# A change to a kernel

A Trainium2 kernel in raw Bass. Each change is traced through the code before it is run; then its result is given, and at the end why.

## The inputs

The reference program's inputs, by name, type and shape:

~~~text
x: float32 [4, 256, 256]
ctx_512: float32 [4, 256, 64]
L0_attn_W_DKV_w: float32 [64, 256]
L0_attn_W_DKV_b: float32 [64]
L0_attn_W_UK_w: float32 [2048, 64]
L0_attn_W_UK_b: float32 [2048]
L0_attn_W_UV_w: float32 [2048, 64]
L0_attn_W_UV_b: float32 [2048]
L0_attn_W_KR_w: float32 [64, 128]
L0_attn_W_KR_b: float32 [64]
L0_attn_W_DQ_w: float32 [192, 256]
L0_attn_W_DQ_b: float32 [192]
L0_attn_W_UQ_w: float32 [2048, 192]
L0_attn_W_UQ_b: float32 [2048]
L0_attn_W_QR_w: float32 [64, 128]
L0_attn_W_QR_b: float32 [64]
L0_attn_W_O_w: float32 [256, 2048]
L0_attn_W_O_b: float32 [256]
L0_xattn_W_k: float32 [64, 64]
L0_xattn_b_k: float32 [64]
L0_xattn_ln_gamma: float32 [256]
L0_xattn_ln_beta: float32 [256]
L0_ffn_w_router: float32 [256]
L0_ffn_wq: float32 [256, 2048]
L0_ffn_bq: float32 [2048]
L0_ffn_wk: float32 [256, 1024]
L0_ffn_bk: float32 [1024]
L0_ffn_wv: float32 [256, 1024]
L0_ffn_bv: float32 [1024]
L0_ffn_wo: float32 [2048, 256]
L0_ffn_w_gate: float32 [256, 1024]
L0_ffn_w_up: float32 [256, 1024]
L0_ffn_w_down: float32 [1024, 256]
L0_ffn_ln1_w: float32 [256]
L0_ffn_ln2_w: float32 [256]
L1_attn_w_qkv: float32 [768, 256]
L1_attn_b_qkv: float32 [768]
L1_attn_w_out: float32 [256, 256]
L1_attn_b_out: float32 [256]
L1_xattn_Wq: float32 [256, 256]
L1_xattn_Wkv_expand: float32 [512, 64]
L1_xattn_Wout: float32 [256, 256]
L1_ffn_gate_weight: float32 [28, 256]
L1_ffn_w_gate: float32 [28, 256, 176]
L1_ffn_w_up: float32 [28, 256, 176]
L1_ffn_w_down: float32 [28, 176, 256]
~~~

## The kernel

This version passes the check below. Parts that the changes do not touch are left out, as marked.

~~~python
from contextlib import ExitStack
import numpy as np
import concourse.bass as bass
from concourse import mybir
F32 = mybir.dt.float32
BF16 = mybir.dt.bfloat16
F32R = mybir.dt.float32r
ALU = mybir.AluOpType
ACT = mybir.ActivationFunctionType
X = mybir.AxisListType.X
NEG = -1.0e30
NCH = 39
class Queue:
# ... lines 14 to 20 left out
    def wait(self, toks):
# ... lines 22 to 25 left out
        for s, v in need.values():
            self.seen[s.name] = v
            self.ops.append(lambda e, s=s, v=v: e.wait_ge(s, v))
    def add(self, fn, toks=(), inc=True):
        self.wait(toks)
# ... lines 31 to 33 left out
        if inc:
            self.n += 1
            self.ops.append(lambda e, fn=fn: fn(e).then_inc(self.sem, 1))
# ... lines 37 to 45 left out
class DmaSem:
# ... lines 47 to 49 left out
    def load(self, q, out, in_, toks=()):
        q.wait(toks)
        self.n += 16
        q.ops.append(lambda e: e.dma_start(out, in_).then_inc(self.sem, 16))
        return (self.sem, self.n)
    def all(self):
        return (self.sem, self.n)
def tt(q, out, a, b, op, w=()):
    return q.add(lambda e: e.tensor_tensor(out, a, b, op), w)
def tsc(q, out, a, s1, s2, op0, op1=None, w=()):
    if op1 is None:
        return q.add(lambda e: e.tensor_scalar(out, a, s1, None, op0), w)
    return q.add(lambda e: e.tensor_scalar(out, a, s1, s2, op0, op1), w)
def stt(q, out, a, s, b, op0, op1, w=()):
    return q.add(lambda e: e.scalar_tensor_tensor(out=out, in0=a, scalar=s, in1=b, op0=op0, op1=op1), w)
def red(q, out, a, op, w=()):
    return q.add(lambda e: e.tensor_reduce(out, a, X, op), w)
def cp(q, out, a, w=()):
    return q.add(lambda e: e.tensor_copy(out, a), w)
def rec(q, out, a, w=()):
    return q.add(lambda e: e.reciprocal(out, a), w)
def act(q, out, a, func, w=(), bias=0.0, scale=1.0, accum=None):
    if accum is not None:
        return q.add(lambda e: e.activation(out, a, func, bias=bias, scale=scale, accum_out=accum), w)
    return q.add(lambda e: e.activation(out, a, func, bias=bias, scale=scale), w)
def acopy(q, out, a, w=()):
    return q.add(lambda e: e.activation(out, a, ACT.Copy), w)
def mm(q, out, l, r, start, stop, w=(), inc=False):
    q.k += l.dtype == F32
    return q.add(lambda e: e.matmul(out, l, r, start=start, stop=stop, skip_group_check=True), w, inc)
def tr(q, out, a, ident, w=(), inc=False):
    return q.add(lambda e: e.transpose(out, a, ident), w, inc)
def program(nc, D, out, debug=None):
    ctx = ExitStack()
    with ctx:
        def sb(name, shape, dt=F32):
            return ctx.enter_context(nc.sbuf_tensor(name, shape, dt))
        def sem(name):
            return ctx.enter_context(nc.semaphore(name))
        PE, V, A, G, SP = [Queue(sem("q_" + n), n == "pool") for n in ("pe", "dve", "act", "pool", "sp")]
        B = [ctx.enter_context(nc.psum_tensor(f"B{i}", [128, 512], F32)) for i in range(8)]
        free = [[] for _ in range(8)]
        x = sb("x", [128, 8, 256])
        xh = sb("xh", [128, 8, 256])
        xT = sb("xT", [128, 2, 1024])
        ctxT = sb("ctxT", [65, 1024])
        ident = sb("ident", [128, 128])
        utri = sb("utri", [128, 128])
        iota1 = sb("iota1", [128, 128])
        identb = sb("identb", [128, 128], BF16)
# ... lines 100 to 106 left out
        R1 = sb("R1", [128, 9248])
        R2 = sb("R2", [128, 13120])
        def view(R, off, *shape, parts=128):
            n = int(np.prod(shape))
            v = R[0:parts, off:off + n]
            if len(shape) == 2:
                v = v.rearrange("p (a b) -> p a b", b=shape[1])
            elif len(shape) == 3:
                v = v.rearrange("p (a b c) -> p a b c", b=shape[1], c=shape[2])
            return v
# ... lines 117 to 125 left out
        def load(group, out_, name, q=None, w=(), src=lambda d: d):
            if group not in dsems:
                dsems[group] = DmaSem(sem("d_" + group))
            return dsems[group].load(q or SP, out_, src(D[name]), w)
        def got(group):
            return dsems[group].all()
        def mark(name):
            MARKS.append((name, {"pe": PE.k, "dve": V.k}))
        def dump(n):
            mark(f"stage {n}")
            if debug:
# ... lines 137 to 139 left out
                t = dsems["dbg"].load(SP, D["dbg"][n], x[:, :, :], toks)
                V.wait([t])
        def barrier():
            toks = [q.now() for q in (PE, V, A, G)]
            for q in (PE, V, A, G, SP):
                q.wait(toks)
# ... lines 146 to 156 left out
        gb = sb("gb", [128, 2, 256])
# ... lines 158 to 173 left out
        load("k", gb[:, :, :], "gb", A)
        load("k", wrb[:, :], "wrb", A)
        load("k", utri[:, :], "utri", A)
        load("k", iota1[:, :], "iota1", A)
# ... lines 178 to 183 stand in the diff
        rope = sb("rope", [128, 2, 128])
        load("f", fgu[:, :, :], "fgu")
        load("f", fwd[:, :, :], "fwd")
        load("f", rope[:, :, :], "rope")
        load("f", bqkv[:, :], "bqkv")
        fg = fgu[:, :, :].rearrange("p a b -> p (a b)")
        w1q = fg[:, 0:1536].rearrange("p (a b) -> p a b", a=2)
        b1q = fg[:, 1536:2304]
        w1o = fg[:, 2304:2816].rearrange("p (a b) -> p a b", a=2)
        b1o = fg[:, 2816:3072]
        xq = sb("xq", [128, 2, 4, 128])
        xk = sb("xk", [64, 4, 128])
        xv = fg[0:64, 3584:3840]
        xo = fg[:, 3072:3584].rearrange("p (a b) -> p a b", a=2)
        gt = sb("gt", [128, 2, 28])
        selm = bqkv[0:84, 0:NCH * 64].bitcast(BF16)
# ... lines 200 to 206 left out
        def ln(t, w, eps=1e-5):
            a = V.add(lambda e: e.bn_stats(st[:, t, :], x[:, t, :]), w)
            a = V.add(lambda e: e.bn_aggr(mv[:, t, :], st[:, t, :]), [a])
            a = tsc(V, rs[:, t:t + 1], mv[:, t, 1:2], eps, None, ALU.add, w=[a])
            a = tt(G, rs[:, t:t + 1], rs[:, t:t + 1], mh[:, 0:1], ALU.pow, [a, t_mh])
            return tsc(V, xh[:, t, :], x[:, t, :], mv[:, t, 0:1], rs[:, t:t + 1], ALU.subtract, ALU.mult, [a])
        def lnx(tiles, w):
            for t in tiles:
                a = V.add(lambda e, t=t: e.bn_stats(st[:, t, :], x[:, t, :]), w)
                a = V.add(lambda e, t=t: e.bn_aggr(mv[:, t, :], st[:, t, :]), [a])
                a = tsc(V, rs[:, t:t + 1], mv[:, t, 1:2], 1e-5, None, ALU.add, w=[a])
                rs_t[t] = tt(G, rs[:, t:t + 1], rs[:, t:t + 1], mh[:, 0:1], ALU.pow, [a, t_mh])
            yield
            for t in tiles:
                xh_t[t] = tsc(V, xh[:, t, :], x[:, t, :], mv[:, t, 0:1], rs[:, t:t + 1], ALU.subtract, ALU.mult, [rs_t[t]])
            yield
        rs_t, xh_t = {}, {}
        def xpose(t, w, bank, eng=None):
# ... lines 225 to 235 left out
        c2 = Carve(R2, 13120)
# ... lines 237 to 252 left out
        O = [c3(2, 128) for _ in range(2)]
# ... lines 254 to 264 left out
        SA = float(128) ** -0.5
# ... lines 266 to 401 left out
        for _ in latents(0, [0, 1, 2, 3, 4, 5]):
# ... lines 403 to 418 left out
        for _ in offsets(0, 3):
# ... lines 420 to 503 left out
        def OP(j):
# ... lines 505 to 512 left out
            if p == 7:
                xv_ = x[:, 2 * b:2 * b + 2, :]
# ... lines 515 to 520 left out
        def tick(n=1):
            for _ in range(n):
                while more and next(more[0], "end") == "end":
                    more.pop(0)
        QP(0)
# ... lines 526 to 541 stand in the diff
                OP(j - 4)
                if (j - 4) % 8 == 7:
                    more.append(x0((j - 4) // 8))
            tick()
# ... lines 546 to 550 left out
        c2 = Carve(R2, 13120)
# ... lines 552 to 588 left out
        a2 = mm(PE, B[2][:, 4:8], ones[:, :], mT[:, 0, :], False, True, (), True)
# ... lines 590 to 603 left out
        free[3], free[4] = [t_x], [t_cs]
# ... lines 605 to 607 left out
        for hf in range(2):
# ... lines 609 to 642 left out
        for i, (eng, h0, nh) in enumerate(((V, 16, 4), (G, 20, 4), (V, 0, 4), (G, 4, 4), (V, 8, 4), (V, 12, 4))):
# ... lines 644 to 656 left out
        qk_t = {}
        for i, h0 in enumerate([16, 20, 0, 4, 8, 12]):
# ... lines 659 to 665 left out
        SF = float(128) ** -0.5
# ... lines 667 to 710 left out
        for hf in range(2):
# ... lines 712 to 721 left out
            th = view(R2, 4096 + hf * 512, 512)
# ... lines 723 to 727 left out
        for nm, dst in (("w1q", w1q), ("b1q", b1q), ("w1o", w1o), ("b1o", b1o), ("xv", xv), ("xo", xo)):
# ... lines 729 to 731 left out
        a2 = tt(V, xs1, xs1, xs, ALU.subtract, [t_h, t_x1])
        a = tt(V, xs1, B[6][:, 0:256], xs1, ALU.add, [a, a2])
        a = tsc(V, xs1, xs1, sm[:, 2:3], None, ALU.mult, w=[a, t_gate])
        for b in range(4):
            bk = (0, 2)[b % 2]
            for c in range(2):
                a2 = mm(PE, B[bk][:, c * 256:c * 256 + 256], SelT[:, 2 * b + c, :], xs1, True, True,
                        [a, t_selT] + free[bk], c == 1)
            xv_ = x[:, 2 * b:2 * b + 2, :]
# ... lines 741 to 746 left out
        def over_r1(name, *shape):
            nonlocal r1_at
            t = nc.alloc_sbuf_tensor_at(name, [128, *shape], F32R, offset=r1_at)
# ... lines 750 to 757 stand in the diff
        ul_ = [over_r1(f"ul{i}", 512) for i in range(2)]
        dh_ = [over_r1(f"dh{i}", 256) for i in range(4)]
        dl_ = [over_r1(f"dl{i}", 256) for i in range(4)]
        c2 = Carve(R2, 13120)
# ... lines 762 to 767 stand in the diff
        Sx = [sT(256) for _ in range(2)]
        oa = [sT(256) for _ in range(2)]
        ms = [c2(16) for _ in range(2)]
        oaT = [c2(2, 128) for _ in range(2)]
# ... lines 772 to 858 stand in the diff
                z_t[b] = zsem[b].load(SP, zin[b % 2], src, [w_t[t - 1], w_t[t]] + ([zt_t[b - 2]] if b >= 2 else []))
        def l1a_out(b):
            for q in range(2):
# ... lines 862 to 870 left out
                op_t[q] = m
                m = tt(V, x[:, t, :], B[1][:, 256:512], x[:, t, :], ALU.add, [m])
                free[1] = [m]
# ... lines 874 to 892 stand in the diff
        kT_ = [c2(4, 256) for _ in range(2)]
# ... lines 894 to 906 stand in the diff
        t_ng = G.add(lambda e: e.tensor_copy(negx3[:, 2, :], negm[:, 0, :]))
        negx = negx3[:, :, :]
        pre = {}
        last_S, last_PV, ox_t, on_t, ot_t = {}, {}, {}, {}, {}
# ... lines 911 to 957 stand in the diff
            mm(PE, B[bk][:, 0:384], identb[:, :], negx, True, False, pre[b] + free[bk] + [t_ng])
            mm(PE, B[bk][:, 0:128], Q[:, 0:128], Kk[:, 0:128], False, True)
            a = mm(PE, B[bk][:, 128:384], Q[:, 128:256], Kk[:, 0:256], False, True, (), True)
            last_S[b] = a
# ... lines 962 to 968 left out
            a = act(A, Px[m][:, 1:3, :].rearrange("p a b -> p (a b)"), B[bk][:, 128:384], ACT.Exp, (),
                    bias=mxx[m][:, 3:4], scale=SX)
            free[bk] = [a]
            xP[i] = a
# ... lines 973 to 1057 stand in the diff
        m8b = [c2(8) for _ in range(2)]
# ... lines 1059 to 1121 stand in the diff
        usp, dsp, g_t, h_t, hrd, hp_t, up_pe = {}, {}, {}, {}, {}, {}, {}
        LAG = 2
        def fetch(n):
            if n < len(steps):
                ring_t[n] = rd[n % NR].load(SP, ring[n % NR], D["wmo"][steps[n][1], :, :], ring_free[n % NR])
# ... lines 1127 to 1133 stand in the diff
                a = acopy(A, dh_[d][:, :], r[:, 512:768], [hrd[n - 4]] if n >= 4 else [])
                b = tt(G, dl_[d][:, :], r[:, 512:768], dh_[d][:, :], ALU.subtract, [a])
                dsp[n] = [a, b]
                ring_free[n % NR] = [b]
                fetch(n + NR)
        def three(out_, lh, ll, rh, rl, start, stop, w, inc=False):
            mm(PE, out_, lh, rh, start, False, w)
            mm(PE, out_, lh, rl, False, False)
            return mm(PE, out_, ll, rh, False, stop, (), inc)
        def moe_up(n):
            hf, c = steps[n]
# ... lines 1145 to 1164 stand in the diff
            free[bk[2]] = [t1]
            m = n % 3
            w = [t1] + ([hrd[n - 3]] if n >= 3 else [])
            a1 = acopy(A, hh_[m][:, :], th, w)
            a2 = tt(G, hl_[m][:, :], th, hh_[m][:, :], ALU.subtract, [a1])
# ... lines 1170 to 1172 left out
        def moe_down(n):
            hf, c = steps[n]
# ... lines 1175 to 1178 left out
            for q in range(4):
                qs = slice(q * 128, q * 128 + 128)
                a = three(B[2 + q // 2][:, (q % 2) * 256:(q % 2) * 256 + 256], hh_[m][:, qs], hl_[m][:, qs],
# ... lines 1182 to 1188 stand in the diff
                    b = tt(V, xv_, B[2 + q][:, :].rearrange("p (q n) -> p q n", q=2), xv_, ALU.add, [a])
                    free[2 + q] = [b]
                    outs.append(dsems["out"].load(SP, D["outv"][:, t0:t0 + 2, :], xv_, [b]))
        def moe(hf):
            n0 = hf * NCH
# ... lines 1194 to 1200 stand in the diff
        dsems["out"] = DmaSem(sem("d_out"))
        for n in range(NR):
            fetch(n)
        def drive(main, side, ratio):
            due = 0.0
            for _ in main:
                due += ratio
                while side is not None and due >= 1.0:
                    due -= 1.0
                    if next(side, "end") == "end":
# ... lines 1211 to 1228 stand in the diff
        if debug:
            SP.wait([dsems["dbg"].all()])
        SP.wait([dsems["out"].all()])
        SP.wait([q.now() for q in (PE, V, A, G)])
# ... lines 1233 to 1269 left out
    hd = lambda w: w.reshape(16, 128, -1).transpose(1, 0, 2)
# ... lines 1271 to 1322 left out
def extra(nc, D, o):
    D["scr"] = nc.dram_tensor("scr", (4, 16, 256, 16), F32).ap()
    D["outv"] = o.rearrange("b (c p) n -> p (b c) n", p=128)
DEBUG = None
def kernel(**inputs):
# ... lines 1328 to 1331 left out
    for name, a in lay(inputs).items():
        arrays[f"in_{name}"] = a
        D[name] = nc.dram_tensor(f"in_{name}", a.shape, mybir.dt.from_np(a.dtype), kind="ExternalInput").ap()
    o = nc.dram_tensor("out_0", (4, 256, 256), F32, kind="ExternalOutput").ap()
    extra(nc, D, o)
    if DEBUG:
        D["dbg"] = nc.dram_tensor("dbg", (5, 128, 8, 256), F32, kind="ExternalOutput").ap()
# ... lines 1339 to 1343 left out
~~~

## The check

Each version is built for the chip and then run in the instruction-level simulator with its race detector on. The run must end, and the outputs must be finite and agree with the reference within bounds. A version can fail by a data race, a semaphore race, a deadlock, NaN or inf, wrong values, a read of memory that it has not written, or a refusal by the build. The simulator fills memory that was never written with NaN and refuses most reads of bytes that still belong to an earlier tile.

## Change 1, to the kernel above

~~~diff
--- before.py
+++ after.py
@@ -178,6 +178,7 @@
         load("kb", identb[:, :], "identb", A)
         load("kb", negm[:, :, :], "negm", A)
         bqkv = sb("bqkv", [128, 4096])
+        fwo_base = (nc.sbuf_base + 31) // 32 * 32
         fwo = sb("fwo", [128, 16, 256])
         fgu = sb("fgu", [128, 2, 2048])
         fwd = sb("fwd", [128, 8, 256])
@@ -526,16 +527,13 @@
         for j in range(NP + 4):
             if j < NP:
                 S(j)
-            tick()
             if 1 <= j <= NP:
                 T(j - 1)
-            tick()
             if j + 1 < NP:
                 QP(j + 1)
             tick()
             if 2 <= j <= NP + 1:
                 PV(j - 2)
-            tick()
             if 3 <= j <= NP + 2:
                 OTr(j - 3)
             if 4 <= j:
@@ -750,8 +748,10 @@
             r1_at += 4 * int(np.prod(shape))
             assert r1_at <= r1_base + 4 * 9248
             return t
-        xTh = over_r1("xTh", 2, 512)
-        xTl = over_r1("xTl", 2, 512)
+        xTh = [over_r1("xTh", 2, 512)]
+        xTl = [over_r1("xTl", 2, 512)]
+        xTh.append(nc.alloc_sbuf_tensor_at("xTh1", [128, 2, 512], F32R, offset=fwo_base))
+        xTl.append(nc.alloc_sbuf_tensor_at("xTl1", [128, 2, 512], F32R, offset=fwo_base + 4096))
         hh_ = [over_r1(f"hh{i}", 512) for i in range(3)]
         hl_ = [over_r1(f"hl{i}", 512) for i in range(3)]
         uh_ = [over_r1(f"uh{i}", 512) for i in range(2)]
@@ -762,6 +762,7 @@
         fwo_ = fwo[:, :, :].rearrange("p a b -> p (a b)")
         fwd_ = fwd[:, :, :].rearrange("p a b -> p (a b)")
         pr = fwo_
+        pr2 = view(R1, 2048, 4096)
         bq = Carve(bqkv, 4096, 2496)
         q1 = [bq(768) for _ in range(2)]
         sT = Carve(SelT[:, :, :].rearrange("p a b -> p (a b)"), 1024)
@@ -772,87 +773,53 @@
         zin = [c2(2, 256) for _ in range(2)]
         wsem = [DmaSem(sem(f"d_scrw{t}")) for t in range(8)]
         zsem = [DmaSem(sem(f"d_scrr{b}")) for b in range(4)]
-        w_t, z_t, zt_t, op_t, oT_t, l1_t, prr = {}, {}, {}, {}, {}, {}, {}
+        w_t, z_t, zt_t, op_t, oT_t, l1_t, prr, prr2, qk_t, m2_t = {}, {}, {}, {}, {}, {}, {}, {}, {}, {}
         V.wait([got("m")])
-        def l1a_proj(t):
-            a = ln(t, [])
-            a = xpose(t, [a], 0)
-            s = t % 2
+        def l1a_mm(t):
             xs_ = [xT[:, k, t * 128:t * 128 + 128] for k in range(2)]
             for k in range(2):
-                b = mm(PE, B[0][:, :], xs_[k], w1q[:, k, 0:512], k == 0, k == 1, [a, got("m")] + free[0], k == 1)
-            w = [l1_t[t - 2]] if t - 2 in l1_t else []
-            free[0] = [tt(V, q1[s][:, 0:512], B[0][:, :], b1q[:, 0:512], ALU.add, [b] + w)]
+                a = mm(PE, B[1][:, :], xs_[k], w1q[:, k, 0:512], k == 0, k == 1, [xt_t[t], got("m")] + free[1], k == 1)
             for k in range(2):
-                b = mm(PE, B[1][:, 0:256], xs_[k], w1q[:, k, 512:768], k == 0, k == 1, free[1], k == 1)
-            b = tt(V, q1[s][:, 512:768], B[1][:, 0:256], b1q[:, 512:768], ALU.add, [b])
-            free[1] = [b]
-            return b
-        def l1a_attn(t, pool, ready):
+                b = mm(PE, B[7][:, 0:256], xs_[k], w1q[:, k, 512:768], k == 0, k == 1, free[7], k == 1)
+            qk_t[t] = (a, b)
+        def l1a_add(t):
+            a, b = qk_t[t]
             s = t % 2
-            q3 = q1[s][:, 0:256].rearrange("p (h o d) -> p h o d", o=1, d=16)
-            k3 = q1[s][:, 256:512].rearrange("p (o g d) -> p o g d", o=1, d=16).to_broadcast([128, 4, 16, 16])
-            sh = [128, 4, 16, 16]
-            reds = []
-            engs = [G, V, G, V] if pool else [V] * 4
-            mt = []
-            for i in range(4):
-                pv4 = pr[:, i * 1024:(i + 1) * 1024].rearrange("p (h g d) -> p h g d", g=16, d=16)
-                mt.append(tt(engs[i], pv4, q3[:, 4 * i:4 * i + 4].to_broadcast(sh), k3, ALU.mult, [ready] + prr.get(i, [])))
-                if not pool:
-                    yield
-            for i in ((1, 3, 0, 2) if pool else range(4)):
-                pv4 = pr[:, i * 1024:(i + 1) * 1024].rearrange("p (h g d) -> p h g d", g=16, d=16)
-                Sv = Sx[s][:, i * 64:i * 64 + 64].rearrange("p (h g) -> p h g", g=16)
-                a = red(V, Sv, pv4, ALU.add, [mt[i]])
-                prr[i] = [a]
-                yield
+            w = m2_t.get(t - 2, [])
+            c = tt(V, q1[s][:, 0:512], B[1][:, :], b1q[:, 0:512], ALU.add, [a] + w)
+            free[1] = [c]
+            c = tt(V, q1[s][:, 512:768], B[7][:, 0:256], b1q[:, 512:768], ALU.add, [b])
+            free[7] = [c]
+            qk_t[t] = c
+        SH = [128, 4, 16, 16]
+        def m1(eng, t, i):
+            q3 = q1[t % 2][:, 0:256].rearrange("p (h o d) -> p h o d", o=1, d=16)
+            k3 = q1[t % 2][:, 256:512].rearrange("p (o g d) -> p o g d", o=1, d=16).to_broadcast(SH)
+            pv4 = pr[:, i * 1024:(i + 1) * 1024].rearrange("p (h g d) -> p h g d", g=16, d=16)
+            m1_t[i] = tt(eng, pv4, q3[:, 4 * i:4 * i + 4].to_broadcast(SH), k3, ALU.mult, [qk_t[t]] + prr.get(i, []))
+        m1_t = {}
+        def r1(t, i):
+            pv4 = pr[:, i * 1024:(i + 1) * 1024].rearrange("p (h g d) -> p h g d", g=16, d=16)
+            Sv = Sx[t % 2][:, i * 64:i * 64 + 64].rearrange("p (h g) -> p h g", g=16)
+            a = red(V, Sv, pv4, ALU.add, [m1_t[i]] + m2_t.get(t - 2, []))
+            prr[i] = [a]
+            return a
+        def smax1(t, a):
+            s = t % 2
             Sv = Sx[s].rearrange("p (h g) -> p h g", g=16)
             a = red(V, ms[s], Sv, ALU.max, [a])
-            msb = ms[s].rearrange("p (h o) -> p h o", o=1).to_broadcast([128, 16, 16])
-            a = tt(V, Sv, Sv, msb, ALU.subtract, [a])
-            a = act(A, Sx[s], Sx[s], ACT.Exp, [a], scale=1.0 / 16.0)
-            yield
+            a = tt(V, Sv, Sv, ms[s].rearrange("p (h o) -> p h o", o=1).to_broadcast([128, 16, 16]), ALU.subtract, [a])
+            return act(A, Sx[s], Sx[s], ACT.Exp, [a], scale=1.0 / 16.0)
+        def smax2(t, a):
+            s = t % 2
+            Sv = Sx[s].rearrange("p (h g) -> p h g", g=16)
             a = red(V, ms[s], Sv, ALU.add, [a])
             a = rec(V, ms[s], ms[s], [a])
-            a = tt(V, Sv, Sv, msb, ALU.mult, [a])
-            yield
-            tP = a
-            mt = []
-            if pool:
-                for i in range(4):
-                    Pg = Sx[s].rearrange("p (h g o) -> p g h o", g=16, o=1)[:, 4 * i:4 * i + 4].to_broadcast(sh)
-                    vg = q1[s][:, 512 + 64 * i:512 + 64 * i + 64].rearrange("p (g o d) -> p g o d", o=1, d=16).to_broadcast(sh)
-                    pv4 = pr[:, i * 1024:(i + 1) * 1024].rearrange("p (g h d) -> p g h d", h=16, d=16)
-                    mt.append(tt(engs[i], pv4, Pg, vg, ALU.mult, [tP] + prr[i]))
-                n = 0
-                for i in (1, 0, 3, 2):
-                    for g in range(4):
-                        a = mm(PE, B[0][:, 0:256], ident[:, :], pr[:, i * 1024 + g * 256:i * 1024 + g * 256 + 256],
-                               n == 0, n == 15, [mt[i]] + free[0], g == 3)
-                        n += 1
-                    prr[i] = [a]
-                a = acopy(A, oa[s], B[0][:, 0:256], [a] + ([oT_t[t - 2]] if t - 2 in oT_t else []))
-                free[0] = [a]
-                l1_t[t] = a
-                yield
-            else:
-                for i in range(4):
-                    P4 = Sx[s][:, i * 64:i * 64 + 64].rearrange("p (h o g) -> p h o g", o=1, g=16).to_broadcast(sh)
-                    vd = q1[s][:, 512:768].rearrange("p (o g d) -> p o d g", o=1, d=16).to_broadcast(sh)
-                    pv4 = pr[:, i * 1024:(i + 1) * 1024].rearrange("p (h d g) -> p h d g", g=16, d=16)
-                    mt.append(tt(V, pv4, P4, vd, ALU.mult, [tP] + prr[i]))
-                    yield
-                for i in range(4):
-                    pv4 = pr[:, i * 1024:(i + 1) * 1024].rearrange("p (h d g) -> p h d g", g=16, d=16)
-                    a = red(V, oa[s][:, i * 64:i * 64 + 64].rearrange("p (h d) -> p h d", d=16), pv4, ALU.add,
-                            [mt[i]] + ([oT_t[t - 2]] if t - 2 in oT_t else []))
-                    prr[i] = [a]
-                    yield
-                l1_t[t] = a
+            return tt(V, Sv, Sv, ms[s].rearrange("p (h o) -> p h o", o=1).to_broadcast([128, 16, 16]), ALU.mult, [a])
+        def to_scr(t, a):
             b, c = divmod(t, 2)
             dst = D["scr"][b, :, c * 128:c * 128 + 128, :].rearrange("h n d -> n h d")
-            w_t[t] = wsem[t].load(SP, dst, oa[s].rearrange("p (h d) -> p h d", d=16), [a])
+            w_t[t] = wsem[t].load(SP, dst, oa[t % 2].rearrange("p (h d) -> p h d", d=16), [a])
             oT_t[t] = w_t[t]
             if c == 1:
                 src = D["scr"][b].rearrange("(q h) (m l) d -> (h m) q (l d)", q=2, l=16)
@@ -874,19 +841,106 @@
                 x3_t[t] = tt(V, x[:, t, :], x[:, t, :], b1o, ALU.add, [m])
                 yield
         x3_t = {}
-        def l1a(tiles, pool):
-            ready = l1a_proj(tiles[0])
+        def l1a_three(tiles):
+            def m2(eng, t, i):
+                Pg = Sx[t % 2].rearrange("p (h g o) -> p g h o", g=16, o=1)[:, 4 * i:4 * i + 4].to_broadcast(SH)
+                vg = q1[t % 2][:, 512 + 64 * i:576 + 64 * i].rearrange("p (g o d) -> p g o d", o=1, d=16).to_broadcast(SH)
+                pv4 = pr2[:, i * 1024:(i + 1) * 1024].rearrange("p (g h d) -> p g h d", h=16, d=16)
+                return tt(eng, pv4, Pg, vg, ALU.mult, [p_t[t]] + prr2.get(i, []))
+            def sums(t, ii):
+                for i in ii:
+                    for g in range(4):
+                        a = mm(PE, B[0][:, 0:256], ident[:, :], pr2[:, i * 1024 + g * 256:i * 1024 + g * 256 + 256],
+                               i == 1 and g == 0, i == 2 and g == 3, [mt[t][i]] + free[0], g == 3)
+                    prr2[i] = [a]
+                if ii[-1] == 2:
+                    a = acopy(A, oa[t % 2], B[0][:, 0:256], [a] + ([oT_t[t - 2]] if t - 2 in oT_t else []))
+                    free[0] = [a]
+                    l1_t[t] = a
+                    to_scr(t, a)
+            p_t, mt = {}, {}
+            l1a_mm(tiles[0])
+            l1a_add(tiles[0])
+            yield
+            for i, e in ((0, G), (1, V), (2, G), (3, V)):
+                m1(e, tiles[0], i)
             yield
             for t in tiles:
-                nxt = ready
-                if t + 1 in tiles:
-                    nxt = l1a_proj(t + 1)
+                nx = t + 1 in tiles
+                r1(t, 1)
+                if nx:
+                    l1a_mm(t + 1)
+                yield
+                r1(t, 3)
+                if t - 1 in mt:
+                    sums(t - 1, (1, 3))
+                yield
+                if nx:
+                    l1a_add(t + 1)
+                r1(t, 0)
+                yield
+                a = r1(t, 2)
+                yield
+                a = smax1(t, a)
+                yield
+                if t - 1 in mt:
+                    sums(t - 1, (0, 2))
+                if nx:
+                    m1(G, t + 1, 0)
+                    m1(V, t + 1, 1)
                     yield
-                yield from l1a_attn(t, pool, ready)
-                ready = nxt
+                    m1(G, t + 1, 2)
+                    m1(V, t + 1, 3)
+                    yield
+                p_t[t] = smax2(t, a)
+                yield
+                mt[t] = {}
+                for i, j in ((1, 0), (3, 2)):
+                    mt[t][i] = m2(V, t, i)
+                    mt[t][j] = m2(G, t, j)
+                    yield
+                m2_t[t] = list(mt[t].values())
                 if t % 2 == 0 and t != tiles[0]:
                     yield from l1a_out(t // 2 - 1)
-            for _ in range(3):
+            t = tiles[-1]
+            sums(t, (1, 3))
+            yield
+            sums(t, (0, 2))
+            for _ in range(5):
+                yield
+            yield from l1a_out(t // 2)
+        def l1a_one(tiles):
+            l1a_mm(tiles[0])
+            l1a_add(tiles[0])
+            yield
+            for t in tiles:
+                s = t % 2
+                if t + 1 in tiles:
+                    l1a_mm(t + 1)
+                for i in range(4):
+                    m1(V, t, i)
+                    yield
+                    a = r1(t, i)
+                    yield
+                a = smax1(t, a)
+                if t + 1 in tiles:
+                    l1a_add(t + 1)
+                yield
+                tP = smax2(t, a)
+                yield
+                for i in range(4):
+                    P4 = Sx[s][:, i * 64:i * 64 + 64].rearrange("p (h o g) -> p h o g", o=1, g=16).to_broadcast(SH)
+                    vd = q1[s][:, 512:768].rearrange("p (o g d) -> p o d g", o=1, d=16).to_broadcast(SH)
+                    pv4 = pr[:, i * 1024:(i + 1) * 1024].rearrange("p (h d g) -> p h d g", g=16, d=16)
+                    a = tt(V, pv4, P4, vd, ALU.mult, [tP] + prr[i])
+                    yield
+                    a = red(V, oa[s][:, i * 64:i * 64 + 64].rearrange("p (h d) -> p h d", d=16), pv4, ALU.add,
+                            [a] + ([oT_t[t - 2]] if t - 2 in oT_t else []))
+                    prr[i] = [a]
+                    yield
+                m2_t[t] = [a]
+                to_scr(t, a)
+            for _ in range(6):
                 yield
             yield from l1a_out(tiles[-1] // 2)
         qT_ = [c2(4, 256) for _ in range(2)]
@@ -894,13 +948,13 @@
         va = [c2(2, 16, 17) for _ in range(2)]
         Px = [c2(3, 128) for _ in range(4)]
         PTx = [c2(3, 128) for _ in range(4)]
-        OxT = c2(4, 256)
+        OxT = [c2(4, 256), view(fwd_, 1024, 4, 256)]
         Ox = view(fwd_, 0, 2, 256)
         OTx = view(fwd_, 512, 2, 256)
         mxx = [c2(4) for _ in range(4)]
         rcx = c2(2, 16)
         t_v1 = [G.add(lambda e, s=s: e.memset(va[s][:, :, :, 16:17], 1.0)) for s in range(2)][-1]
-        t_ox = G.add(lambda e: e.memset(OxT, 0.0))
+        t_ox = [G.add(lambda e, i=i: e.memset(OxT[i], 0.0)) for i in range(2)][-1]
         negx3 = sb("negx3", [128, 3, 128], BF16)
         G.add(lambda e: e.memset(negx3[:, 1, :], 0.0))
         G.add(lambda e: e.tensor_copy(negx3[:, 0, :], negm[:, 0, :]), [got("kb")])
@@ -911,47 +965,68 @@
         xP, xT_t, xPT, xPV = {}, {}, {}, {}
         SX = 0.25
         x4_t = {}
-        def l1x_pre(b):
+        def xbank(b):
+            return (2, 3, 4, 5, 6) if b < 2 else (0, 0, 1, 7, 1)
+        def l1x_kv(b):
             s = b % 2
-            for t in (2 * b, 2 * b + 1):
-                a = ln(t, [x3_t[t]])
-                a = xpose(t, [a], 6, V)
+            bk = xbank(b)[4]
             bs = slice(b * 256, b * 256 + 256)
             w = [last_S[b - 2]] if b >= 2 else []
             toks = []
-            yield
+            for g in range(2):
+                for cc in range(2):
+                    m = mm(PE, B[bk][:, cc * 256:cc * 256 + 256], xk[:, 2 * g + cc, :], ctxT[0:64, bs], True, True,
+                           [got("l")] + free[bk], cc == 1)
+                m = acopy(A, kT_[s][:, 2 * g:2 * g + 2, :], B[bk][:, :].rearrange("p (c n) -> p c n", c=2), [m] + w)
+                free[bk] = [m]
+                toks.append(m)
+                yield
+            w = [last_PV[b - 2]] if b >= 2 else []
+            for c in range(2):
+                m = mm(PE, B[bk][:, c * 256:c * 256 + 256], ctxT[0:64, (2 * b + c) * 128:(2 * b + c) * 128 + 128], xv,
+                       True, True, [got("m")] + free[bk], c == 1)
+            for c in range(2):
+                m2 = acopy(A, va[s][:, c, :, 0:16], B[bk][:, c * 256:c * 256 + 256].rearrange("p (h d) -> p h d", d=16),
+                           [m, t_v1] + w)
+            free[bk] = [m2]
+            pre[b] = toks + [m2]
+            yield
+        def xpair(b, bk, dsts):
+            for i, t in enumerate((2 * b, 2 * b + 1)):
+                for c in range(2):
+                    a = tr(PE, B[bk][:, (2 * c + i) * 128:(2 * c + i) * 128 + 128], xh[:, t, c * 128:(c + 1) * 128],
+                           ident[:, :], [xh_t[t]] + free[bk], i == 1 and c == 1)
+            src = B[bk][:, :].rearrange("p (c n) -> p c n", c=2)
+            r = dsts(src, a)
+            free[bk] = r
+            return r
+        def l1x_pre(b):
+            s = b % 2
+            bk = xbank(b)[4]
+            bs = slice(b * 256, b * 256 + 256)
+            yield from lnx((2 * b, 2 * b + 1), [x3_t[2 * b], x3_t[2 * b + 1]])
+            a = xpair(b, bk, lambda src, a: [acopy(A, xT[:, :, bs], src, [a])])
+            yield
+            w = [last_S[b - 2]] if b >= 2 else []
             for g in range(2):
                 for cc in range(2):
                     c = 2 * g + cc
                     for k in range(2):
-                        m = mm(PE, B[7][:, cc * 256:cc * 256 + 256], xq[:, k, c, :], xT[:, k, bs],
-                               k == 0, k == 1, [a, got("l")] + free[7], k == 1 and cc == 1)
-                m = acopy(A, qT_[s][:, 2 * g:2 * g + 2, :], B[7][:, :].rearrange("p (c n) -> p c n", c=2), [m] + w)
-                free[7] = [m]
-                toks.append(m)
-                yield
-                for cc in range(2):
-                    m = mm(PE, B[6][:, cc * 256:cc * 256 + 256], xk[:, 2 * g + cc, :], ctxT[0:64, bs], True, True,
-                           free[6], cc == 1)
-                m = cp(V, kT_[s][:, 2 * g:2 * g + 2, :], B[6][:, :].rearrange("p (c n) -> p c n", c=2), [m] + w)
-                free[6] = [m]
-                toks.append(m)
-                yield
-            w = [last_PV[b - 2]] if b >= 2 else []
-            for c in range(2):
-                m = mm(PE, B[7][:, c * 256:c * 256 + 256], ctxT[0:64, (2 * b + c) * 128:(2 * b + c) * 128 + 128], xv,
-                       True, True, free[7], c == 1)
-            for c in range(2):
-                m2 = acopy(A, va[s][:, c, :, 0:16], B[7][:, c * 256:c * 256 + 256].rearrange("p (h d) -> p h d", d=16),
-                           [m, t_v1] + w)
-            free[7] = [m2]
-            pre[b] = toks + [m2]
-            yield
+                        m = mm(PE, B[bk][:, cc * 256:cc * 256 + 256], xq[:, k, c, :], xT[:, k, bs],
+                               k == 0, k == 1, a + [got("l")] + free[bk], k == 1 and cc == 1)
+                m = acopy(A, qT_[s][:, 2 * g:2 * g + 2, :], B[bk][:, :].rearrange("p (c n) -> p c n", c=2), [m] + w)
+                free[bk] = [m]
+                pre[b].append(m)
+                if g == 0:
+                    yield
+            preq[b] = True
+            yield
+        preq = {}
         def xs_step(b, h):
             i = b * 16 + h
             s = b % 2
             c, j = divmod(h, 4)
-            bk = 2 + i % 2
+            bk = xbank(b)[i % 2]
             r = slice(32 * j, 32 * j + 32)
             Q = qT_[s][r, c, :]
             Kk = kT_[s][r, c, :]
@@ -973,85 +1048,97 @@
         def xt_step(b, h):
             i = b * 16 + h
             m = i % 4
+            bk = xbank(b)[2]
             for c in range(3):
-                a = tr(PE, B[4][:, c * 128:c * 128 + 128], Px[m][:, c, :], ident[:, :], [xP[i]] + free[4], c == 2)
+                a = tr(PE, B[bk][:, c * 128:c * 128 + 128], Px[m][:, c, :], ident[:, :], [xP[i]] + free[bk], c == 2)
             xT_t[i] = a
             w = [a] + ([xPV[i - 4]] if i >= 4 else [])
-            a = acopy(A, PTx[m], B[4][:, 0:384].rearrange("p (c n) -> p c n", c=3), w)
-            free[4] = [a]
+            a = acopy(A, PTx[m], B[bk][:, 0:384].rearrange("p (c n) -> p c n", c=3), w)
+            free[bk] = [a]
             xPT[i] = a
         def xpv_step(b, h):
             i = b * 16 + h
             s = b % 2
             m = i % 4
             c, j = divmod(h, 4)
-            o = B[5][32 * j:32 * j + 17, 0:256]
-            mm(PE, o, va[s][:, 0, h, :], PTx[m][:, 0:2, :], True, False, [xPT[i]] + free[5])
+            bk = xbank(b)[3]
+            o = B[bk][32 * j:32 * j + 17, 0:256]
+            mm(PE, o, va[s][:, 0, h, :], PTx[m][:, 0:2, :], True, False, [xPT[i]] + free[bk])
             a = mm(PE, o[:, 128:256], va[s][:, 1, h, :], PTx[m][:, 2, :], False, True, (), True)
             xPV[i] = a
             last_PV[b] = a
             for_rows = slice(32 * j, 32 * j + 17)
-            a = cp(V, OxT[for_rows, c, :], o, [a, t_ox] + ([ox_t[b - 1]] if b - 1 in ox_t else []))
-            free[5] = [a]
+            a = cp(V, OxT[s][for_rows, c, :], o, [a, t_ox] + ([ox_t[b - 2]] if b >= 2 else []))
+            free[bk] = [a]
             ot_t[b] = a
         def x_end(b):
+            bk = xbank(b)[4]
             for qc in range(2):
                 for c in range(4):
-                    m = tr(PE, B[6][:, c * 128:c * 128 + 128], OxT[:, c, qc * 128:qc * 128 + 128], ident[:, :],
-                           [ot_t[b]] + free[6], c == 3)
+                    m = tr(PE, B[bk][:, c * 128:c * 128 + 128], OxT[b % 2][:, c, qc * 128:qc * 128 + 128], ident[:, :],
+                           [ot_t[b]] + free[bk], c == 3)
                 if qc == 1:
                     ox_t[b] = m
-                src = B[6][:, :].rearrange("p (h d) -> p h d", d=32)
+                src = B[bk][:, :].rearrange("p (h d) -> p h d", d=32)
                 a = rec(V, rcx[:, qc, :], src[:, :, 16], [m])
                 a = tt(V, Ox[:, qc, :].rearrange("p (h d) -> p h d", d=16), src[:, :, 0:16],
                        rcx[:, qc, :].rearrange("p (h o) -> p h o", o=1).to_broadcast([128, 16, 16]), ALU.mult,
                        [a] + ([on_t[b - 1]] if b - 1 in on_t else []))
-                free[6] = [a]
-            yield
+                free[bk] = [a]
+                yield
             for c in range(2):
                 for qc in range(2):
-                    m = tr(PE, B[6][:, c * 256 + qc * 128:c * 256 + qc * 128 + 128], Ox[:, qc, c * 128:c * 128 + 128],
-                           ident[:, :], [a] + free[6], c == 1 and qc == 1)
+                    m = tr(PE, B[bk][:, c * 256 + qc * 128:c * 256 + qc * 128 + 128], Ox[:, qc, c * 128:c * 128 + 128],
+                           ident[:, :], [a] + free[bk], c == 1 and qc == 1)
             on_t[b] = m
-            m = acopy(A, OTx, B[6][:, :].rearrange("p (c n) -> p c n", c=2), [m] + ([x4_pe[b - 1]] if b - 1 in x4_pe else []))
-            free[6] = [m]
+            m = acopy(A, OTx, B[bk][:, :].rearrange("p (c n) -> p c n", c=2), [m] + ([x4_pe[b - 1]] if b - 1 in x4_pe else []))
+            free[bk] = [m]
+            yield
             for qc in range(2):
                 for k in range(2):
-                    a = mm(PE, B[7][:, qc * 256:qc * 256 + 256], OTx[:, k, qc * 128:qc * 128 + 128], xo[:, k, :],
-                           k == 0, k == 1, [m] + free[7], k == 1 and qc == 1)
+                    a = mm(PE, B[bk][:, qc * 256:qc * 256 + 256], OTx[:, k, qc * 128:qc * 128 + 128], xo[:, k, :],
+                           k == 0, k == 1, [m] + free[bk], k == 1 and qc == 1)
             x4_pe[b] = a
             xv_ = x[:, 2 * b:2 * b + 2, :]
-            a = tt(V, xv_, B[7][:, :].rearrange("p (q n) -> p q n", q=2), xv_, ALU.add, [a])
-            free[7] = [a]
+            a = tt(V, xv_, B[bk][:, :].rearrange("p (q n) -> p q n", q=2), xv_, ALU.add, [a])
+            free[bk] = [a]
             x4_t[b] = a
             yield
         x4_pe = {}
-        def l1x(b0, first_pre=True):
-            if first_pre:
-                yield from l1x_pre(b0)
-            late = []
+        def l1x(b0):
             heads = [(b, h) for b in (b0, b0 + 1) for h in range(16)]
-            extra_ = []
+            extra_ = [l1x_kv(b0), l1x_kv(b0 + 1)]
+            def extra():
+                if extra_ and next(extra_[0], "end") == "end":
+                    extra_.pop(0)
+            asked = []
             for i in range(len(heads) + 4):
                 if i < len(heads):
+                    b = heads[i][0]
+                    while b not in preq:
+                        if b not in asked and 2 * b + 1 in x3_t:
+                            asked.append(b)
+                            extra_.append(l1x_pre(b))
+                        extra()
+                        yield
                     xs_step(*heads[i])
-                    if i == 6:
+                    if i >= 4 and b0 + 1 not in asked and 2 * b0 + 3 in x3_t:
+                        asked.append(b0 + 1)
                         extra_.append(l1x_pre(b0 + 1))
                 if 2 <= i <= len(heads) + 1:
                     xt_step(*heads[i - 2])
                 if i >= 4:
                     xpv_step(*heads[i - 4])
-                    if heads[i - 4][1] == 15:
-                        b = heads[i - 4][0]
+                    b, hd = heads[i - 4]
+                    if hd == 15:
                         extra_.append(x_end(b))
-                        if b == b0:
-                            extra_.append(router(2 * b, 2 * b + 1))
-                if extra_ and next(extra_[0], "end") == "end":
-                    extra_.pop(0)
-                yield
+                        extra_.append(router(b))
+                yield
+                if extra_:
+                    extra()
+                    yield
             for g in extra_:
                 yield from g
-            yield from router(2 * b0 + 2, 2 * b0 + 3)
         xTm = xT
         p30 = [c2(30) for _ in range(2)]
         r30 = [c2(30) for _ in range(2)]
@@ -1059,63 +1146,64 @@
         rr = [c2(4) for _ in range(2)]
         cwr = [c2(28) for _ in range(2)]
         cwp = [sb(f"cwp{i}", [128, 3, 28], BF16) for i in range(2)]
-        cwT = fg[0:84, 3840:4096].bitcast(BF16)
+        cwT = [fg[0:84, 3840:4096].bitcast(BF16), fwo_[0:84, 2048:2304].bitcast(BF16)]
         for i in range(2):
             G.add(lambda e, i=i: e.memset(p30[i][:, 28:29], 2.0))
             t_pad = G.add(lambda e, i=i: e.memset(p30[i][:, 29:30], 3.0))
         cw_t, cwc_t, xs_t = {}, {}, {}
-        moe_last = []
-        def router(*tiles):
-            for t in tiles:
-                s = t % 2
-                bk = 6 + s
-                hs = slice((t % 4) * 128, (t % 4) * 128 + 128)
-                a = ln(t, [x4_t[t // 2]])
-                for c in range(2):
-                    a2 = tr(PE, B[bk][:, c * 128:c * 128 + 128], xh[:, t, c * 128:c * 128 + 128], ident[:, :],
-                            [a] + free[bk], c == 1)
-                src = B[bk][:, 0:256].rearrange("p (c n) -> p c n", c=2)
-                f = acopy(A, xT[:, :, t * 128:t * 128 + 128], src, [a2])
-                h_ = acopy(A, xTh[:, :, hs], src, moe_last)
-                l_ = tt(V, xTl[:, :, hs], src, xTh[:, :, hs], ALU.subtract, [h_])
-                free[bk] = [h_, l_]
-                xs_t[t] = l_
-                yield
+        def router(b):
+            tl = (2 * b, 2 * b + 1)
+            hf, c0 = divmod(b, 2)
+            bk = xbank(b)[4]
+            hs = slice(c0 * 256, c0 * 256 + 256)
+            yield from lnx(tl, [x4_t[b]])
+            def parts(src, a):
+                f = acopy(A, xT[:, :, b * 256:b * 256 + 256], src, [a])
+                h_ = acopy(A, xTh[hf][:, :, hs], src)
+                return [tt(V, xTl[hf][:, :, hs], src, xTh[hf][:, :, hs], ALU.subtract, [h_])]
+            xs_t[b] = xpair(b, bk, parts)
+            yield
+            a = xs_t[b]
+            for s, t in enumerate(tl):
                 for k in range(2):
-                    a = mm(PE, B[bk][:, 256:284], xT[:, k, t * 128:t * 128 + 128], gt[:, k, :], k == 0, k == 1,
-                           [f, l_] + free[bk], k == 1)
-                lg = B[bk][:, 256:284]
-                a = V.add(lambda e, s=s, lg=lg: e.tensor_reduce(rr[s][:, 0:1], lg, X, ALU.max, negate=True), [a])
+                    m = mm(PE, B[bk][:, s * 32:s * 32 + 28], xT[:, k, t * 128:t * 128 + 128], gt[:, k, :], k == 0, k == 1,
+                           a + free[bk], k == 1)
+            for s, t in enumerate(tl):
+                lg = B[bk][:, s * 32:s * 32 + 28]
+                a = V.add(lambda e, s=s, lg=lg: e.tensor_reduce(rr[s][:, 0:1], lg, X, ALU.max, negate=True), [m])
                 a = act(A, p30[s][:, 0:28], lg, ACT.Exp, [a, t_pad], bias=rr[s][:, 0:1], accum=rr[s][:, 1:2])
-                free[bk] = [a]
-                yield
-                a = rec(V, rr[s][:, 2:3], rr[s][:, 1:2], [a])
-                a = tsc(V, p30[s][:, 0:28], p30[s][:, 0:28], rr[s][:, 2:3], None, ALU.mult, w=[a])
-                a = V.add(lambda e, s=s: e.max(m8b[s], p30[s]), [a])
-                a = V.add(lambda e, s=s: e.match_replace(r30[s], m8b[s], p30[s], 0.0), [a])
-                a = tt(V, r30[s][:, 0:28], p30[s][:, 0:28], r30[s][:, 0:28], ALU.subtract, [a])
-                a = red(V, rr[s][:, 3:4], r30[s][:, 0:28], ALU.add, [a])
-                a = tsc(V, rr[s][:, 3:4], rr[s][:, 3:4], 1e-20, None, ALU.add, w=[a])
-                a = rec(V, rr[s][:, 3:4], rr[s][:, 3:4], [a])
-                a = tsc(V, cwr[s], r30[s][:, 0:28], rr[s][:, 3:4], None, ALU.mult, w=[a])
-                w = [cw_t[t - 2]] if t >= 2 else []
-                a = cp(V, cwp[s][:, 0, :], cwr[s], [a] + w)
-                a = tt(V, cwr[s], cwr[s], cwp[s][:, 0, :], ALU.subtract, [a])
-                a = cp(V, cwp[s][:, 1, :], cwr[s], [a])
-                a = tt(V, cwr[s], cwr[s], cwp[s][:, 1, :], ALU.subtract, [a])
-                a = cp(V, cwp[s][:, 2, :], cwr[s], [a])
-                yield
-                pb = B[bk][:, :].bitcast(BF16)
-                a = tr(PE, pb[0:84, 0:128], cwp[s][:, :, :].rearrange("p a b -> p (a b)"), identb[:, :],
-                       [a] + free[bk], True)
-                cw_t[t] = a
-                a = cp(V, cwT[:, hs], pb[0:84, 0:128], [a] + moe_last)
-                free[bk] = [a]
-                cwc_t[t] = a
-                yield
+            free[bk] = [a]
+            yield
+            tk = [[a], [a]]
+            for f in (lambda s, w: rec(V, rr[s][:, 2:3], rr[s][:, 1:2], w),
+                      lambda s, w: tsc(V, p30[s][:, 0:28], p30[s][:, 0:28], rr[s][:, 2:3], None, ALU.mult, w=w),
+                      lambda s, w: V.add(lambda e: e.max(m8b[s], p30[s]), w),
+                      lambda s, w: V.add(lambda e: e.match_replace(r30[s], m8b[s], p30[s], 0.0), w),
+                      lambda s, w: tt(V, r30[s][:, 0:28], p30[s][:, 0:28], r30[s][:, 0:28], ALU.subtract, w),
+                      lambda s, w: red(V, rr[s][:, 3:4], r30[s][:, 0:28], ALU.add, w),
+                      lambda s, w: tsc(V, rr[s][:, 3:4], rr[s][:, 3:4], 1e-20, None, ALU.add, w=w),
+                      lambda s, w: rec(V, rr[s][:, 3:4], rr[s][:, 3:4], w),
+                      lambda s, w: tsc(V, cwr[s], r30[s][:, 0:28], rr[s][:, 3:4], None, ALU.mult, w=w),
+                      lambda s, w: cp(V, cwp[s][:, 0, :], cwr[s], w + ([cw_t[b - 1]] if b else [])),
+                      lambda s, w: tt(V, cwr[s], cwr[s], cwp[s][:, 0, :], ALU.subtract, w),
+                      lambda s, w: cp(V, cwp[s][:, 1, :], cwr[s], w),
+                      lambda s, w: tt(V, cwr[s], cwr[s], cwp[s][:, 1, :], ALU.subtract, w),
+                      lambda s, w: cp(V, cwp[s][:, 2, :], cwr[s], w)):
+                for s in range(2):
+                    tk[s] = [f(s, tk[s])]
+            yield
+            pb = B[bk][:, :].bitcast(BF16)
+            for s in range(2):
+                a = tr(PE, pb[0:84, s * 128:s * 128 + 128], cwp[s][:, :, :].rearrange("p a b -> p (a b)"), identb[:, :],
+                       tk[s] + free[bk], True)
+            cw_t[b] = a
+            a = cp(V, cwT[hf][:, hs], pb[0:84, 0:256], [a])
+            free[bk] = [a]
+            cwc_t[b] = a
+            yield
         NR = 2
         ring = [c2(768) for _ in range(NR)]
-        thb = [view(fwd_, 1024 + 512 * i, 512) for i in range(2)]
+        thb = [gb[:, :, :].rearrange('p a b -> p (a b)'), sb('thb', [128, 512])[:, :]]
         rd = [DmaSem(sem(f"ring{i}")) for i in range(NR)]
         steps = [(hf, c) for hf in range(2) for c in range(NCH)]
         ring_t, ring_free = {}, [[] for _ in range(NR)]
@@ -1127,7 +1215,7 @@
         def wsplit(n):
             if n < len(steps):
                 s, r, d = n % 2, ring[n % NR], n % 4
-                w = [ring_t[n]] + ([up_pe[n - 2]] if n >= 2 else [])
+                w = [ring_t[n]] + ([up_pe[n - 2]] if n >= 2 else [l1_t[5]])
                 a = acopy(A, uh_[s][:, :], r[:, 0:512], w)
                 b = tt(G, ul_[s][:, :], r[:, 0:512], uh_[s][:, :], ALU.subtract, [a])
                 usp[n] = [a, b]
@@ -1145,20 +1233,21 @@
             s = n % 2
             Wh = uh_[s][:, :].rearrange("p (j m) -> p j m", m=128)
             Wl = ul_[s][:, :].rearrange("p (j m) -> p j m", m=128)
-            bk = [4 + (3 * n + i) % 4 for i in range(3)]
+            bk = [4, 5, 6]
             for u in range(2):
                 for k in range(2):
-                    a = three(B[bk[u]][:, :], Wh[:, 2 * k + u, :], Wl[:, 2 * k + u, :], xTh[:, k, :], xTl[:, k, :],
-                              k == 0, k == 1, usp[n] + [xs_t[4 * hf + q] for q in range(4)] + free[bk[u]], k == 1)
+                    a = three(B[bk[u]][:, :], Wh[:, 2 * k + u, :], Wl[:, 2 * k + u, :], xTh[hf][:, k, :], xTl[hf][:, k, :],
+                              k == 0, k == 1, usp[n] + xs_t[2 * hf] + xs_t[2 * hf + 1] + free[bk[u]], k == 1)
                 if u == 0:
                     g_ = a
+                    t1 = act(A, thb[s], B[4][:, :], ACT.Silu, [g_] + ([hp_t[n - 2]] if n >= 2 else []))
+                    free[bk[0]] = [t1]
+                    yield
             up_pe[n] = a
-            a = mm(PE, B[bk[2]][:, :], selm[:, c * 128:c * 128 + 128], cwT, True, True,
-                   [cwc_t[4 * hf + q] for q in range(4)] + [got("lb")] + free[bk[2]], True)
+            a = mm(PE, B[bk[2]][:, :], selm[:, c * 128:c * 128 + 128], cwT[hf], True, True,
+                   [cwc_t[2 * hf], cwc_t[2 * hf + 1]] + [got("lb")] + free[bk[2]], True)
             gp, up, cb = [B[i][:, :] for i in bk]
             th = thb[s]
-            t1 = act(A, th, gp, ACT.Silu, [g_] + ([hp_t[n - 2]] if n >= 2 else []))
-            free[bk[0]] = [t1]
             t1 = tt(V, th, up, th, ALU.mult, [t1, a])
             free[bk[1]] = [t1]
             t1 = tt(V, th, cb, th, ALU.mult, [t1])
@@ -1182,7 +1271,6 @@
                           dh_[n % 4][:, :], dl_[n % 4][:, :], False, c == NCH - 1, h_t[n] + dsp[n], q == 3)
             hrd[n] = a
             if c == NCH - 1:
-                moe_last[:] = [a]
                 for q in range(2):
                     t0 = 4 * hf + 2 * q
                     xv_ = x[:, t0:t0 + 2, :]
@@ -1194,7 +1282,8 @@
             for c in range(NCH + LAG):
                 if c < NCH:
                     wsplit(n0 + c + 1)
-                    moe_up(n0 + c)
+                    yield from moe_up(n0 + c)
+                    yield
                 if c >= LAG:
                     moe_down(n0 + c - LAG)
                 yield
@@ -1211,18 +1300,29 @@
                         side = None
             return side
         mark("L1 start")
-        for _ in l1a(range(0, 4), True):
+        for tl in ((0, 1), (2, 3, 4, 5, 6, 7)):
+            for _ in lnx(tl, []):
+                pass
+        xt_t = {}
+        for t in range(8):
+            xt_t[t] = xpose(t, [xh_t[t]], 2 + t % 4)
+        xt_t = {t: xt_t[7] for t in range(8)}
+        side = l1a_three(range(0, 6))
+        while 1 not in x3_t:
+            next(side)
+        mark("L1A b0")
+        side = drive(l1x(0), side, 0.8)
+        for _ in side or ():
             pass
-        mark("L1A h0")
-        side = l1a(range(4, 8), False)
-        side = drive(l1x(0), side, 1.0)
         wsplit(0)
         mark("L1X h0")
-        side = drive(moe(0), side, 2.0)
+        def second():
+            yield from l1a_one(range(6, 8))
+            yield from l1x(2)
+        side = drive(moe(0), second(), 1.2)
+        mark("MoE h0")
         for _ in side or ():
             pass
-        mark("MoE h0")
-        drive(l1x(2), None, 0)
         mark("L1X h1")
         drive(moe(1), None, 0)
         mark("end")
~~~

### Trace

1. The hunks in order.
- 178: `fwo_base`, the start of `fwo`.
- 527: three of the four printed `tick()` calls leave the layer-0 loop.
- 748: `xTh1` and `xTl1` are placed over `fwo`.
- 762: `pr2` is R1 floats 2048..6143.
- 773 and 841: `l1a` splits into `l1a_three` (tiles 0-5) and `l1a_one` (6, 7), on banks 0, 1, 7.
- 948: `OxT[1]` is `fwd_` 1024..2047.
- 965: `xbank`, `l1x_kv`, `xpair`, `l1x_pre`.
- 1048: per-batch banks for `xt_step`, `xpv_step`, `x_end`; new `l1x` driver.
- 1146: `router(b)` handles two tiles in one bank; `cwT[1]` in `fwo_`; `thb` becomes `gb` plus a new 2 KiB tensor; `moe_last` goes.
- 1215: `wsplit(0)` and `wsplit(1)` wait on `l1_t[5]`.
- 1233, 1271, 1282: `moe_up` on fixed banks 4, 5, 6, now a generator.
- 1300: new top-level order.

2. Ticks. Fewer steps of `more` run per trip. What drains the remainder stands in lines 546-550, which are left out.

3. Aliases over `fwo`. `xTh1` takes bytes 0..4095 and `xTl1` 4096..8191. `cwT[1]` is floats 2048..2303, bytes 8192..9215, so the three are disjoint. All overlap `pr`. Can `pr` still be in use? Its last users are the V ops of `l1a_one`, and `second()` finishes `l1a_one` before `l1x(2)`. In `router(2)`, A writes `xTh[1]` after the transposes, which wait on `xh_t[t]`, a later count on V's semaphore. `moe(1)` reads these tensors after `xs_t[2] + xs_t[3]` and `cwc_t[2], cwc_t[3]`. Separate buffers per half also make the removed `moe_last` waits unnecessary.

4. `pr2`. Taking `over_r1` from the start of R1 (that line is left out): `xTh` 0..1023, `xTl` 1024..2047, `hh_` 2048..3583, `hl_` 3584..5119, `uh_` 5120..6143. So `pr2` covers `hh_`, `hl_` and `uh_`. The last reader of `pr2` is `sums(5, (0, 2))`, followed by the copy `l1_t[5]`. `wsplit(0)` and `wsplit(1)` wait on it before writing `uh_`, and the writes of `hh_` and `hl_` descend from `usp[n]`. The side is drained before `wsplit(0)`, so the key exists.

5. `l1a_three` by hand.
- t=0: `r1(0,1)`, `l1a_mm(1)` on B1/B7 behind `free[1]` and `free[7]`, no sums, `l1a_add(1)` into `q1[1]`.
- t=2: `sums(1,(1,3))` opens B0 with start at i=1, g=0, and `sums(1,(0,2))` stops it at i=2, g=3: 16 matmuls in one group. `l1a_out(0)` comes only at the end of the trip, after the group is closed and `w_t[1]` and `z_t[0]` are set.
- `l1a_add(3)` overwrites `q1[1]` behind `m2_t[1]`, which includes the G readers. `r1(2,i)` overwrites `Sx[0]` behind `m2_t[0]`. `m1` waits on `prr[i]` and `m2` on `prr2[i]`.
- t=5: no next tile; the tail runs both sums and then `l1a_out(2)`.
Meanwhile `l1x(0)` stays on banks 2..6. Any bank that `l1a_out` uses besides B1 is in lines left out.

6. `l1a_one`. `l1a_add(6)` waits on `m2_t[4]` and `l1a_add(7)` on `m2_t[5]`. The reduce into `oa[s]` waits on `oT_t[t - 2]`, the DMA that read it. G operands throughout are SBUF only.

7. Top level. `xt_t[7]` stands for all eight transposes. That holds if `xpose` evacuates on one engine; its body is left out.

8. `l1x` keys. `extra_` runs in order, so `pre[b]` exists before `l1x_pre(b)` appends to it, and `x4_t[b]` exists before `router(b)`. For b=1 the loop yields until `x3_t[3]` appears, and `drive` advances the side by 0.8 per yield. For b=2 and 3, `last_S`, `last_PV`, `ox_t[b-2]` and `cw_t[b-1]` are already filled. Every token names an instruction already queued, so no wait cycle arises.

9. Shared banks for b≥2. Scores alternate between 0 and 0, so each `xs_step` after the first of b=2 waits on `free[0]`, the last Exp of the previous head. Bank 1 serves `xt_step` and every extra. Does any generator hold bank 1 across a `yield`? `l1x_kv`, `l1x_pre`, the four parts of `x_end` and `router` each set `free[bk]` to their last reader before yielding. `moe(0)` holds 2..6 only. `OxT[1]` is zeroed by G with no token passed; what precedes it (lines 741-746) is left out, as is any later use of `gb`.

10. `router(0)`, bk=6. In `parts`, A copies twice and V's subtract waits on `h_`, so one engine at a time touches the bank. The logit matmuls write columns 0..27 (s=0) and 32..59 (s=1). The second start clears bits only after the first group has ended, and `m` is the last matmul. The read loop then queues:
- V1: `tensor_reduce(rr[0][:, 0:1], B6[:, 0:28])`, waits on `[m]`.
- A1: Exp of `B6[:, 0:28]`, waits on `[V1, t_pad]`.
- V2: `tensor_reduce(rr[1][:, 0:1], B6[:, 32:60])`, waits on `[m]` alone.
- A2: Exp of `B6[:, 32:60]`, waits on V2.

Is V2 ordered against A1? A1 waits on V1's count, not V2's. V2 has no token from A, and no `yield` lies between V1 and V2. Both become ready when V1 ends, and both read bank 6 on all 128 partitions. Before the change the two tiles sat in banks `6 + s`, each with a serial V-then-A chain. The Trainium skill, "PSUM — Partial Sum Buffer", states that two engines on one bank and quadrant at once raise a collision. That includes a ScalarE read against a VectorE read, and disjoint columns do not help. A1 and V2 form such a pair, and it repeats for b=1 in bank 6 and for b=2, 3 in bank 1.

11. Rest of `router`. The V chains start from A2, which follows both reduces. The bf16 transposes land at columns 0 and 128, aligned and of even length, and the copy waits on the second.

12. `moe_up`. The Silu on B4 waits on `g_` while PE fills B5. V reads B5 and B6 after `[t1, a]`, where `a` is the later matmul. `free[4]`, `free[5]` and `free[6]` are all set on each trip. The generator is consumed by `yield from`.

13. Space. The printed tensors sum to about 185 KiB with the new 2 KiB. The left-out allocations prevent a total.

14. Weighing. Steps 3 to 9, 11 and 12 close on printed waits or rest on unseen lines. Step 10 leaves a missing order that is present on every schedule, first met in `router(0)` during `l1x(0)`. The run is expected to stop there on the bank conflict between A1 and V2. A pass would need the detector to tolerate two engines reading one bank.

Verdict before the run: it fails with a data race (chance of passing: 30 in 100).

### Result

The version failed with a data race.

~~~text
PsumBankConflict: PSUM bank conflict (core 0): Activation READ(B6) and the earlier DVE READ(B6) both use PSUM bank 6, partitions 0-31, and nothing orders them: the earlier instruction is DVE instruction #843 and engine Activation is only synchronized with DVE instructions through #842.
Prior Instruction I-6653 : DVE TensorReduce out=[dt.float32@R2_set+11036:[[13120, 128], [1, 1]]] in=[dt.float32@B6_set+32:[[512, 128], [1, 28]]] op=AluOpType.max axis=AxisListType.X negate=True  update:S[q_dve]++1
Current Instruction I-8448 : ACT Activation wait:S[q_pool]>=63 out=[dt.float32@R2_set+10896:[[13120, 128], [1, 28]], dt.float32@R2_set+11033:[[13120, 128], [1, 1]]] in=[dt.float32@B6_set:[[512, 128], [1, 28]], dt.float32@R2_set+11032:[[13120, 128], [1, 1]], 1, 0] func=ActivationFunctionType.Exp  update:S[q_act]++1
~~~

## Trying a fix

Step 10 found this: DVE #843 is its V2, the reduce at B6 offset 32, and the Activation is A1, synchronized only through V1, #842. Both reduces must be queued first and every Exp must wait on the second; one loop serves all four batches.

~~~diff
--- before.py
+++ after.py
@@ -1171,6 +1171,8 @@
             for s, t in enumerate(tl):
                 lg = B[bk][:, s * 32:s * 32 + 28]
-                a = V.add(lambda e, s=s, lg=lg: e.tensor_reduce(rr[s][:, 0:1], lg, X, ALU.max, negate=True), [m])
-                a = act(A, p30[s][:, 0:28], lg, ACT.Exp, [a, t_pad], bias=rr[s][:, 0:1], accum=rr[s][:, 1:2])
+                m = V.add(lambda e, s=s, lg=lg: e.tensor_reduce(rr[s][:, 0:1], lg, X, ALU.max, negate=True), [m])
+            for s in range(2):
+                lg = B[bk][:, s * 32:s * 32 + 28]
+                a = act(A, p30[s][:, 0:28], lg, ACT.Exp, [m, t_pad], bias=rr[s][:, 0:1], accum=rr[s][:, 1:2])
             free[bk] = [a]
             yield
~~~

After the first loop `m` is the second reduce, which follows the first on V, so neither Exp can meet a DVE read of the bank. `free[bk]` and the V chains still start from the second Exp. No tensor or instruction is added, and no wait points forward. The open risk is what the stop hid: the later batches on banks 0, 1 and 7, the reuse of `fwo`, and the expert loop. Their printed waits close, so a pass is likelier than not. Chance of passing: 70 in 100.

The patched version passed the check.

The pass confirms the cure: both reduces of the bank end before either Exp (simulator only, not run on a chip). It takes away the overlap of the first Exp with the second reduce, which was the fault. Through the rebound `m` the second reduce now also takes the first reduce's token as a wait, which the pair does not need. "Both reduces must be queued first" is too strong: a wait of the second reduce on the first Exp would also order the pair. The pass covers the change as a whole; no hunk was tested alone.

## Why change 1 failed

The rule comes from the Trainium skill, "PSUM — Partial Sum Buffer": two engines on one bank and quadrant at once collide, reads against reads and disjoint columns included. Before the change `bk = 6 + s` gave each tile its own bank, with a serial reduce-then-Exp chain. A chip would be harmed whenever the two reads overlap: that page reports status 1004 and mostly wrong data for colliding readers (this kernel on a chip: not run).

The trace in hindsight. Step 10 decided it and named the reported pair. Step 1 miscounts: the layer-0 loop prints five `tick()` calls, the fifth after `more.append(x0((j - 4) // 8))`, so three of five leave and two stay; this does not touch the failure. The result settles step 14's doubt: the detector does not tolerate two engines reading one bank and quadrant when nothing orders the two reads. The patched version differs only in that loop, so the other suspicions did not stop its run. Steps 2, 4, 5, 7, 9 and 13 rested partly on left-out lines: the drain of `more`, the start of `over_r1`, the banks of `l1a_out`, `xpose`, what precedes the `OxT[1]` memset and any later use of `gb`, and the allocations.

To carry over. When a change packs more results into one PSUM bank, list each pair of accesses to it by different engines (TensorE writes, and VectorE and ScalarE reads or writes) that share a quadrant, and find the waits that order it; disjoint columns and read-only access do not exempt such a pair.
